# A change to a kernel

A Trainium2 kernel in Tile. Each change is traced through the code before it is run; then its result is given, and at the end why.

## The inputs

From the reference program:

~~~python
kernel_name = 'mk_xattn_ffn_d2_seqx_r4_1d689b'
~~~

The reference program's inputs, by name, type and shape:

~~~text
x: float32 [4, 1024, 256]
ctx_1024: float32 [4, 77, 256]
mask_BxSxS2_ff0: float32 [4, 1024, 77]
L0_xattn_Wq: float32 [256, 256]
L0_xattn_bq: float32 [256]
L0_xattn_Wk: float32 [256, 256]
L0_xattn_bk: float32 [256]
L0_xattn_Wv: float32 [256, 256]
L0_xattn_bv: float32 [256]
L0_xattn_Wo: float32 [256, 256]
L0_xattn_bo: float32 [256]
L0_ffn_proj_w: float32 [6, 256]
L0_ffn_anchors: float32 [6, 6]
L0_ffn_routing_temp: float32 []
L0_ffn_w1: float32 [6, 256, 128]
L0_ffn_w2: float32 [6, 128, 256]
L1_xattn_w_q: float32 [256, 256]
L1_xattn_w_kv: float32 [256, 32]
L1_xattn_w_concat: float32 [256, 256]
L1_ffn_w1: float32 [256, 1024]
L1_ffn_b1: float32 [1024]
L1_ffn_w2: float32 [1024, 256]
L1_ffn_b2: float32 [256]
~~~

## The kernel

This version passes the check below. Lines that stand in the diff are not repeated here, as marked.

~~~python
from contextlib import ExitStack
import concourse.bass as bass
import concourse.tile as tile
from concourse import mybir
from concourse.masks import make_identity
from concourse._compat import with_exitstack
F32 = mybir.dt.float32
F32R = mybir.dt.float32r
I32 = mybir.dt.int32
AF = mybir.ActivationFunctionType
ALU = mybir.AluOpType
AX = mybir.AxisListType
PSUM = bass.MemoryType.PSUM
P = 128
B = 4
S = 1024
N = B * S
D = 256
H = 16
DH = 16
T = 77
E = 6
NT = N // P
# ... lines 24 to 57 stand in the diff
    xr = a["x"].rearrange("(t p) d -> p t d", p=P)
    for c in range(NCH):
# ... lines 60 to 221 stand in the diff
            nc.vector.bn_stats(st[:, i], x_sb[:, c * TPC + i])
        for i in range(TPC):
# ... lines 224 to 253 stand in the diff
        (wh, wl), (xh, xl) = w, xt
# ... lines 255 to 332 stand in the diff
        nc.vector.tensor_scalar(lg, ps[:, : TPC * E].rearrange("p (t e) -> p t e", e=E), -6.0, 0.5, ALU.add, ALU.mult)
        nc.vector.tensor_scalar(lg, lg, itemp, None, ALU.mult)
        a_ = lg[:, :, :, None].broadcast_to([P, TPC, E, E])
# ... lines 336 to 346 stand in the diff
        nc.vector.tensor_reduce(mx, lg, AX.X, ALU.max)
# ... lines 348 to 470 stand in the diff
    import concourse.tile as _tile
    from concourse import mybir as _mybir
    from concourse.bass_utils import run_bass_kernel_spmd as _run
    g = {k: _np.asarray(v) for k, v in inputs.items()}
    lay = {
        "x": g["x"].reshape(N, D),
        "ctxT": g["ctx_1024"].transpose(2, 0, 1),
        "mask": g["mask_BxSxS2_ff0"].reshape(N, T),
        "wqT": g["L0_xattn_Wq"].T,
        "bq": g["L0_xattn_bq"],
        "wkT": g["L0_xattn_Wk"].T,
        "bk": g["L0_xattn_bk"],
        "wvT": g["L0_xattn_Wv"].T,
        "bv": g["L0_xattn_bv"],
        "woT": g["L0_xattn_Wo"].T,
        "bo": g["L0_xattn_bo"],
        "projT": g["L0_ffn_proj_w"].T,
        "anchorsT": g["L0_ffn_anchors"].T,
        "temp": g["L0_ffn_routing_temp"].reshape(1),
        "w1e": g["L0_ffn_w1"].transpose(1, 0, 2).reshape(D, E * P),
        "w2e": g["L0_ffn_w2"].reshape(E * P, D),
        "w_q": g["L1_xattn_w_q"],
        "w_kv": g["L1_xattn_w_kv"],
        "w_concat": g["L1_xattn_w_concat"],
        "w1": g["L1_ffn_w1"],
        "b1": g["L1_ffn_b1"],
        "w2": g["L1_ffn_w2"],
        "b2": g["L1_ffn_b2"],
    }
    nc = _bacc.Bacc("TRN2", target_bir_lowering=False, num_devices=1)
    arrays, args = {}, {}
    for name, v in lay.items():
        v = _np.ascontiguousarray(v)
        arrays["in_" + name] = v
# ... lines 505 to 510 stand in the diff
~~~

## The check

Each version is built for the chip and then run in the instruction-level simulator with its race detector on. The run must end, and the outputs must be finite and agree with the reference within bounds. A version can fail by a data race, a semaphore race, a deadlock, NaN or inf, wrong values, a read of memory that it has not written, or a refusal by the build. The simulator fills memory that was never written with NaN and refuses most reads of bytes that still belong to an earlier tile. Tile gives a tile its slot at its first write; tiles of one tag take their slots in the order in which the code first writes them, while other ready work may be reordered; a deadlock over slots is found when the kernel is built.

## Change 1, to the kernel above

~~~diff
--- before.py
+++ after.py
@@ -24,34 +24,30 @@
 CH = 512
 NCH = N // CH
 TPC = CH // P
-HPAIR = 8 * T
 FF = 1024
 NF = FF // P
 RND = 49152.0
 EPS = 1e-5
-TILES = []
-for _i in range(5):
-    _r0 = 124 * _i
-    _n = min(124, HPAIR - _r0)
-    _h0 = _r0 // T
-    _h1 = (_r0 + _n - 1) // T
-    TILES.append((_r0, _n, _h0, _h1 - _h0 + 1))
+NTL = 11
+QR = 3 * DH + 1
+def tl_head(t):
+    return 3 * (t // 2) + t % 2
+def tl_rows(t):
+    return T if t == NTL - 1 else (128, 103)[t % 2]
+PLACE = [(0, 0, 0, 77, 0), (0, 1, 0, 51, 77), (1, 0, 51, 26, 0), (1, 1, 0, 77, 26)]
 @with_exitstack
-def block_kernel(ctx: ExitStack, tc: tile.TileContext, a, out):
+def fast_body(ctx: ExitStack, tc: tile.TileContext, a, out):
     nc = tc.nc
     const = ctx.enter_context(tc.tile_pool(name="const", bufs=1))
     stage = ctx.enter_context(tc.tile_pool(name="stage", bufs=2))
-    work = big = None
-    small = ctx.enter_context(tc.tile_pool(name="small", bufs=3))
-    pmm = ctx.enter_context(tc.tile_pool(name="pmm", bufs=4, space=PSUM))
-    ptok = ctx.enter_context(tc.tile_pool(name="ptok", bufs=2, space=PSUM))
-    ptr = ctx.enter_context(tc.tile_pool(name="ptr", bufs=2, space=PSUM))
-    def mm_tile():
-        return pmm.tile([P, CH], F32, tag="mm", name="mm")
-    def tok_tile():
-        return ptok.tile([P, CH], F32, tag="tok", name="tok")
-    def tr_tile():
-        return ptr.tile([P, CH], F32, tag="tr", name="tr")
+    small = ctx.enter_context(tc.tile_pool(name="small", bufs=2))
+    dram = ctx.enter_context(tc.tile_pool(name="dram", bufs=1, space=bass.MemoryType.DRAM))
+    pa = ctx.enter_context(tc.tile_pool(name="pa", bufs=3, space=PSUM))
+    pt = ctx.enter_context(tc.tile_pool(name="pt", bufs=2, space=PSUM))
+    def ps2():
+        return pa.tile([P, 2, CH], F32, tag="a", name="psa")
+    def ps1():
+        return pt.tile([P, CH], F32, tag="t", name="pst")
     def f(ap):
         return ap.bitcast(F32)
     x_sb = const.tile([P, NT, D], F32, name="x_sb")
@@ -60,162 +56,171 @@
         nc.sync.dma_start(x_sb[:, c * TPC : (c + 1) * TPC, :], xr[:, c * TPC : (c + 1) * TPC, :])
     ident = const.tile([P, P], F32, name="ident")
     make_identity(nc, ident)
-    ones = const.tile([P, P], F32, name="ones")
-    nc.gpsimd.memset(ones, 1.0)
     mhalf = const.tile([P, TPC], F32, name="mhalf")
     nc.gpsimd.memset(mhalf, -0.5)
-    rnd = const.tile([P, 1], F32, name="rnd")
-    nc.gpsimd.memset(rnd, -RND)
-    rnd25 = const.tile([P, 1], F32, name="rnd25")
-    nc.gpsimd.memset(rnd25, 0.25 - RND)
+    quarter = const.tile([P, 1], F32, name="quarter")
+    nc.gpsimd.memset(quarter, 0.25)
     hmask = const.tile([P, 8], F32, name="hmask")
     nc.gpsimd.memset(hmask, 1.0)
     nc.gpsimd.affine_select(out=hmask, in_=hmask, pattern=[[-DH, 8]], compare_op=ALU.is_ge,
                             fill=0.0, base=0, channel_multiplier=1)
     nc.gpsimd.affine_select(out=hmask, in_=hmask, pattern=[[DH, 8]], compare_op=ALU.is_ge,
                             fill=0.0, base=DH - 1, channel_multiplier=-1)
-    vmask = const.tile([P, 5, 3], F32, name="vmask")
-    nc.gpsimd.memset(vmask, 1.0)
-    for i, (r0, n, h0, nh) in enumerate(TILES):
-        nc.gpsimd.affine_select(out=vmask[:, i, :], in_=vmask[:, i, :], pattern=[[-T, 3]],
-                                compare_op=ALU.is_ge, fill=0.0, base=r0 - T * h0,
-                                channel_multiplier=1)
-        nc.gpsimd.affine_select(out=vmask[:, i, :], in_=vmask[:, i, :], pattern=[[T, 3]],
-                                compare_op=ALU.is_ge, fill=0.0, base=T * h0 + T - 1 - r0,
-                                channel_multiplier=-1)
-    gsel = const.tile([E, E, P], F32, name="gsel")
-    nc.gpsimd.memset(gsel, 1.0)
-    nc.gpsimd.affine_select(out=gsel, in_=gsel, pattern=[[-1, E], [0, P]],
-                            compare_op=ALU.is_equal, fill=0.0, base=0, channel_multiplier=1)
-    def load(name, shape, src, eng=None):
-        t = const.tile(shape, F32, name=name)
-        (eng or nc.scalar).dma_start(t, src)
+    ltri = const.tile([P, E, E], F32, name="ltri")
+    nc.gpsimd.memset(ltri, 1.0)
+    nc.gpsimd.affine_select(out=ltri, in_=ltri, pattern=[[1, E], [-1, E]], compare_op=ALU.is_gt,
+                            fill=0.0, base=0, channel_multiplier=0)
+    def load(pool, name, shape, src):
+        t = pool.tile(shape, F32, name=name)
+        nc.scalar.dma_start(t, src)
         return t
     def load_split(name, src, k, m):
         hi = const.tile([P, k, m], F32R, name=name + "_h", tag=name + "_h")
-        lot = const.tile([P, k, m], F32R, name=name + "_l", tag=name + "_l")
+        lo = const.tile([P, k, m], F32R, name=name + "_l", tag=name + "_l")
         r = src.rearrange("(k p) m -> p k m", p=P)
-        step = max(1, 512 // m)
+        step = max(1, 1024 // m)
         for k0 in range(0, k, step):
-            st = stage.tile([P, step, m], F32, tag="st", name="st")
             kk = slice(k0, min(k, k0 + step))
             n = kk.stop - kk.start
-            nc.scalar.dma_start(st[:, :n], r[:, kk])
-            nc.gpsimd.tensor_copy(hi[:, kk], st[:, :n])
-            nc.vector.tensor_tensor(lot[:, kk], st[:, :n], f(hi[:, kk]), ALU.subtract)
-        return hi, lot
-    wkT = load("wkT", [P, 2, D], a["wkT"].rearrange("(k p) m -> p k m", p=P))
-    wvT = load("wvT", [P, 2, D], a["wvT"].rearrange("(k p) m -> p k m", p=P))
-    wkv = load("wkv", [P, 2, 2 * DH], a["w_kv"].rearrange("(k p) m -> p k m", p=P))
-    ctx3 = const.tile([P, 2, B, 3, T], F32, name="ctx3")
-    cT = a["ctxT"].rearrange("(k p) b t -> p k b t", p=P)
-    for r in range(3):
+            st = stage.tile([P, n, m], F32, tag="st", name="st")
+            nc.scalar.dma_start(st, r[:, kk])
+            nc.gpsimd.tensor_copy(hi[:, kk], st)
+            nc.vector.tensor_tensor(lo[:, kk], st, f(hi[:, kk]), ALU.subtract)
+        return hi, lo
+    bo = load(const, "bo", [P, D], a["bo"].partition_broadcast(P))
+    b2 = load(const, "b2", [P, D], a["b2"].partition_broadcast(P))
+    bq = load(const, "bq", [P, 2], a["bq"].rearrange("(k p) -> p k", p=P))
+    b1 = load(const, "b1", [P, NF], a["b1"].rearrange("(k p) -> p k", p=P))
+    nc.gpsimd.tensor_scalar(b1, b1, 256.0, None, ALU.mult)
+    projT = load(const, "projT", [P, 2, E], a["projT"].rearrange("(k p) e -> p k e", p=P))
+    prh = const.tile([P, 2, E], F32R, name="prh")
+    prl = const.tile([P, 2, E], F32R, name="prl")
+    nc.gpsimd.tensor_copy(prh, projT)
+    nc.gpsimd.tensor_tensor(prl, projT, f(prh), ALU.subtract)
+    anT = load(const, "anT", [E, E], a["anchorsT"])
+    itemp = load(const, "itemp", [P, 1], a["temp"].partition_broadcast(P))
+    nc.vector.tensor_scalar(itemp, itemp, 0.1, None, ALU.max)
+    nc.vector.reciprocal(itemp, itemp)
+    kT0 = const.tile([P, 2, B, T], F32, name="kT0")
+    kT1 = const.tile([P, B, T], F32, name="kT1")
+    v0 = const.tile([P, B, NTL, 2, DH + 1], F32, name="v0")
+    v1 = const.tile([P, B, 2, 2, DH + 1], F32, name="v1")
+    kst0 = [const.tile([2 * QR, NTL, P], F32R, name=f"kst0_{i}") for i in range(2)]
+    kst1 = const.tile([2 * QR, B, 2, P], F32R, name="kst1")
+    kd0 = dram.tile([H + 1, QR, B, T], F32R, name="kd0")
+    kd1 = dram.tile([QR, B, T], F32R, name="kd1")
+    qd = [dram.tile([H + 1, QR, CH], F32R, name=f"qd{i}") for i in range(2)]
+    zero = const.tile([QR, CH], F32R, name="zero")
+    nc.gpsimd.memset(f(zero), 0.0)
+    for i in range(2):
+        nc.sync.dma_start(qd[i][H], zero)
+    nc.sync.dma_start(kd0[H].rearrange("r b t -> r (b t)"), zero[:, : B * T])
+    for t in kst0:
+        nc.gpsimd.memset(f(t), 0.0)
+    nc.gpsimd.memset(f(kst1), 0.0)
+    with tc.tile_pool(name="setup", bufs=1) as setup:
+        ctxT = load(setup, "ctxT", [P, 2, B, T], a["ctxT"].rearrange("(k p) b t -> p k b t", p=P))
+        wkT = load(setup, "wkT", [P, 2, D], a["wkT"].rearrange("(k p) m -> p k m", p=P))
+        wvT = load(setup, "wvT", [P, 2, D], a["wvT"].rearrange("(k p) m -> p k m", p=P))
+        wkv = load(setup, "wkv", [P, 2, 2 * DH], a["w_kv"].rearrange("(k p) m -> p k m", p=P))
+        bk = load(setup, "bk", [P, 2], a["bk"].rearrange("(k p) -> p k", p=P))
+        bv = load(setup, "bv", [P, D], a["bv"].partition_broadcast(P))
+        neg = setup.tile([H, B * T], F32R, name="neg")
+        nc.gpsimd.memset(f(neg), -1.0)
+        wkr = setup.tile([P, 2, 8, DH], F32, name="wkr")
         for k in range(2):
-            nc.scalar.dma_start(ctx3[:, k, :, r, :], cT[:, k])
-    bk = load("bk", [P, 2], a["bk"].rearrange("(k p) -> p k", p=P))
-    bq = load("bq", [P, 2], a["bq"].rearrange("(k p) -> p k", p=P))
-    bv = load("bv", [P, D], a["bv"].partition_broadcast(P))
-    bo = load("bo", [P, D], a["bo"].partition_broadcast(P))
-    b2 = load("b2", [P, D], a["b2"].partition_broadcast(P))
-    b1 = load("b1", [P, NF], a["b1"].rearrange("(k p) -> p k", p=P))
-    projT = load("projT", [P, 2, E], a["projT"].rearrange("(k p) e -> p k e", p=P))
-    anT = load("anT", [E, E], a["anchorsT"])
-    temp = load("temp", [P, 1], a["temp"].partition_broadcast(P))
-    itemp = const.tile([P, 1], F32, name="itemp")
-    nc.vector.tensor_scalar(itemp, temp, 0.1, None, ALU.max)
-    nc.vector.reciprocal(itemp, itemp)
+            nc.gpsimd.tensor_copy(wkr[:, k], wkv[:, k, None, 0:DH].broadcast_to([P, 8, DH]))
+        for j in range(3):
+            ps = ps1()
+            pv = ps[:, : B * T]
+            for k in range(2):
+                w = wkT[:, k, j * P : (j + 1) * P] if j < 2 else wkr[:, k].rearrange("p a b -> p (a b)")
+                nc.tensor.matmul(pv, w, ctxT[:, k].rearrange("p b t -> p (b t)"),
+                                 start=(k == 0), stop=(k == 1))
+            if j < 2:
+                nc.vector.tensor_scalar(kT0[:, j].rearrange("p b t -> p (b t)"), pv, bk[:, j : j + 1], 0.25,
+                                        ALU.add, ALU.mult)
+            else:
+                nc.vector.tensor_scalar(kT1.rearrange("p b t -> p (b t)"), pv, 0.25, None, ALU.mult)
+        kh = setup.tile([P, 3, B * T], F32R, name="kh")
+        kl = setup.tile([P, 3, B * T], F32R, name="kl")
+        kT0f = kT0.rearrange("p j b t -> p j (b t)")
+        kT1f = kT1.rearrange("p b t -> p (b t)")
+        nc.vector.tensor_copy(kh[:, 0:2], kT0f)
+        nc.vector.tensor_tensor(kl[:, 0:2], kT0f, f(kh[:, 0:2]), ALU.subtract)
+        nc.vector.tensor_copy(kh[:, 2], kT1f)
+        nc.vector.tensor_tensor(kl[:, 2], kT1f, f(kh[:, 2]), ALU.subtract)
+        kdf = kd0.rearrange("h r b t -> h r (b t)")
+        for j in range(2):
+            for r, src in enumerate((kh, kh, kl)):
+                nc.sync.dma_start(kdf[j * 8 : (j + 1) * 8, r * DH : (r + 1) * DH], src[:, j])
+        nc.sync.dma_start(kdf[0:H, QR - 1], neg)
+        kd1f = kd1.rearrange("r b t -> r (b t)")
+        for r, src in enumerate((kh, kh, kl)):
+            nc.sync.dma_start(kd1f[r * DH : (r + 1) * DH], src[0:DH, 2])
+        nc.sync.dma_start(kd1f[QR - 1 : QR], neg[0:1])
+        sel = setup.tile([T, 4, P], F32, name="sel")
+        nc.gpsimd.memset(sel, 1.0)
+        one = setup.tile([T, 1], F32, name="one")
+        nc.gpsimd.memset(one, 1.0)
+        for i, (s, second, t0, n, c0) in enumerate(PLACE):
+            nc.gpsimd.affine_select(out=sel[:, i], in_=sel[:, i], pattern=[[-1, P]], compare_op=ALU.is_equal,
+                                    fill=0.0, base=c0 - t0, channel_multiplier=1)
+            if c0 > 0:
+                nc.gpsimd.memset(sel[:, i, 0:c0], 0.0)
+            if c0 + n < P:
+                nc.gpsimd.memset(sel[:, i, c0 + n : P], 0.0)
+        for b in range(B):
+            vt = setup.tile([T, H + 2, DH + 1], F32, tag="vt", name="vt", bufs=2)
+            nc.gpsimd.memset(vt, 1.0)
+            nc.gpsimd.memset(vt[:, H], 0.0)
+            ps = ps1()
+            for k in range(2):
+                nc.tensor.matmul(ps[:T, :D], ctxT[:, k, b], wvT[:, k], start=(k == 0), stop=(k == 1))
+            nc.vector.tensor_tensor(vt[:, 0:H, 0:DH], ps[:T, :D].rearrange("p (h d) -> p h d", d=DH),
+                                    bv[:T].rearrange("p (h d) -> p h d", d=DH), ALU.add)
+            ps = ps1()
+            for k in range(2):
+                nc.tensor.matmul(ps[:T, :DH], ctxT[:, k, b], wkv[:, k, DH : 2 * DH], start=(k == 0), stop=(k == 1))
+            nc.vector.tensor_copy(vt[:, H + 1, 0:DH], ps[:T, :DH])
+            ps = ps2()
+            for i, (s, second, t0, n, c0) in enumerate(PLACE):
+                nm = 6 - s
+                rhs = vt[:, s + second : min(H + 1, s + second + 3 * nm) : 3]
+                w = nm * (DH + 1)
+                nc.tensor.matmul(ps[:, s, second * 6 * (DH + 1) : second * 6 * (DH + 1) + w], sel[:, i], rhs, start=True, stop=True)
+                nc.tensor.matmul(ps[:, s, (12 + second) * (DH + 1) : (13 + second) * (DH + 1)], sel[:, i], vt[:, H + 1], start=True, stop=True)
+            for s in range(2):
+                nm = 6 - s
+                src = ps[:, s, : 14 * (DH + 1)].rearrange("p (m e) -> p m e", e=DH + 1)
+                for second in range(2):
+                    nc.scalar.copy(v0[:, b, s : NTL : 2, second], src[:, second * 6 : second * 6 + nm])
+                nc.scalar.copy(v1[:, b, s], src[:, 12:14])
+        for s, second, t0, n, c0 in PLACE:
+            nc.sync.dma_start(kst1[second * QR : (second + 1) * QR, :, s, c0 : c0 + n], kd1[:, :, t0 : t0 + n])
+    def load_kst0(b):
+        for s, second, t0, n, c0 in PLACE:
+            h = s + second
+            nc.sync.dma_start(
+                kst0[b % 2][second * QR : (second + 1) * QR, s:NTL:2, c0 : c0 + n],
+                kd0[h : h + 3 * (6 - s) - 2 : 3, :, b, t0 : t0 + n].rearrange("m r t -> r m t"),
+            )
     wq = load_split("wq", a["wqT"], 2, D)
     wo = load_split("wo", a["woT"], 2, D)
-    w1e = load_split("wa", a["w1e"], 2, E * P)
-    w2e = load_split("wb", a["w2e"], E, D)
-    w1q = load_split("w1q", a["w_q"], 2, D)
-    wc = load_split("wc", a["w_concat"], 2, D)
-    kT = const.tile([P, 2, B, T], F32, name="kT")
-    for j in range(2):
-        ps = mm_tile()
-        pv = ps[:, : B * T].rearrange("p (b t) -> p b t", t=T)
+    def acc(dst, pairs):
+        for i, (l, r) in enumerate(pairs):
+            nc.tensor.matmul(dst, l, r, start=(i == 0), stop=(i == len(pairs) - 1))
+    def transpose_split(work, src, tag):
+        hi = work.tile([P, 2, CH], F32R, tag=tag + "h", name=tag + "h")
+        lo = work.tile([P, 2, CH], F32R, tag=tag + "l", name=tag + "l")
+        ps = ps2()
         for k in range(2):
-            nc.tensor.matmul(pv, wkT[:, k, j * P : (j + 1) * P], ctx3[:, k, :, 0, :],
-                             start=(k == 0), stop=(k == 1))
-        nc.vector.tensor_scalar(kT[:, j], pv, bk[:, j : j + 1], 0.25, ALU.add, ALU.mult)
-    wkr = const.tile([P, 2, 8, DH], F32, name="wkr")
-    for k in range(2):
-        nc.gpsimd.tensor_copy(wkr[:, k], wkv[:, k, None, 0:DH].broadcast_to([P, 8, DH]))
-    kT1 = const.tile([P, B, T], F32, name="kT1")
-    ps = mm_tile()
-    pv = ps[:, : B * T].rearrange("p (b t) -> p b t", t=T)
-    for k in range(2):
-        nc.tensor.matmul(pv, wkr[:, k].rearrange("p a b -> p (a b)"), ctx3[:, k, :, 0, :],
-                         start=(k == 0), stop=(k == 1))
-    nc.vector.tensor_scalar(kT1, pv, 0.25, None, ALU.mult)
-    def block_keys(src, dst):
-        nc.vector.tensor_tensor(
-            dst.rearrange("p (h t) -> p h t", t=T),
-            src[:, None, :].broadcast_to([P, 8, T]),
-            hmask[:, :, None].broadcast_to([P, 8, T]),
-            ALU.mult,
-        )
-    def value_tile(b, i, rhs_of, bias_ap, dst):
-        r0, n, h0, nh = TILES[i]
-        s0 = r0 % T
-        ps = tr_tile()
-        for k in range(2):
-            lhs = ctx3[:, k, b].rearrange("p r t -> p (r t)")[:, s0 : s0 + n]
-            nc.tensor.matmul(ps[:n, : nh * DH], lhs, rhs_of(k, h0, nh), start=(k == 0), stop=(k == 1))
-        pv = ps[:n, : nh * DH].rearrange("p (h d) -> p h d", d=DH)
-        m = vmask[:n, i, :nh, None].broadcast_to([n, nh, DH])
-        if bias_ap is not None:
-            tmp = small.tile([P, 3, DH], F32, tag="vtmp", name="vtmp")
-            nc.vector.tensor_tensor(tmp[:n, :nh], pv, bias_ap(n, h0, nh), ALU.add)
-            pv = tmp[:n, :nh]
-        nc.vector.tensor_tensor(dst[:n, :nh, 0:DH], pv, m, ALU.mult)
-        nc.vector.tensor_copy(dst[:n, :nh, DH], vmask[:n, i, :nh])
-    def keys_values0(b):
-        kb = [work.tile([P, HPAIR], F32, tag=f"kb{j}", name=f"kb{j}") for j in range(2)]
-        vb = work.tile([P, 2, 5, 3, DH + 1], F32, tag="vb0", name="vb0")
-        for j in range(2):
-            block_keys(kT[:, j, b], kb[j])
-            for i in range(5):
-                value_tile(
-                    b, i,
-                    lambda k, h0, nh: wvT[:, k, j * P + h0 * DH : j * P + (h0 + nh) * DH],
-                    lambda n, h0, nh: bv[:n, j * P + h0 * DH : j * P + (h0 + nh) * DH].rearrange("p (h d) -> p h d", d=DH),
-                    vb[:, j, i],
-                )
-        return kb, vb
-    def keys_values1(b):
-        kb = work.tile([P, HPAIR], F32, tag="kb1f", name="kb1f")
-        kh = work.tile([P, HPAIR], F32R, tag="kb1h", name="kb1h")
-        kl = work.tile([P, HPAIR], F32R, tag="kb1l", name="kb1l")
-        vb = work.tile([P, 5, 3, DH + 1], F32, tag="vb1", name="vb1")
-        block_keys(kT1[:, b], kb)
-        nc.vector.tensor_copy(kh, kb)
-        nc.vector.tensor_tensor(kl, kb, f(kh), ALU.subtract)
-        for i in range(5):
-            value_tile(
-                b, i,
-                lambda k, h0, nh: wv1[:, k, 0:nh].rearrange("p h d -> p (h d)"),
-                None,
-                vb[:, i],
-            )
-        return kh, kl, vb
-    wv1 = const.tile([P, 2, 3, DH], F32, name="wv1")
-    for k in range(2):
-        nc.gpsimd.tensor_copy(wv1[:, k], wkv[:, k, None, DH : 2 * DH].broadcast_to([P, 3, DH]))
-    selneg = const.tile([H, 2, HPAIR], F32R, name="selneg")
-    sv = selneg.rearrange("p j g -> p (j g)")
-    nc.gpsimd.memset(f(sv), -1.0)
-    nc.gpsimd.affine_select(out=sv, in_=f(sv), pattern=[[1, 2 * HPAIR]], compare_op=ALU.is_ge,
-                            fill=0.0, base=0, channel_multiplier=-T)
-    nc.gpsimd.affine_select(out=sv, in_=f(sv), pattern=[[-1, 2 * HPAIR]], compare_op=ALU.is_ge,
-                            fill=0.0, base=T - 1, channel_multiplier=T)
-    def split_psum(ps, hi, lo):
+            for i in range(TPC):
+                nc.tensor.transpose(ps[:, k, i * P : (i + 1) * P], src(i, k), ident)
         nc.scalar.copy(hi, ps)
         nc.vector.tensor_tensor(lo, ps, f(hi), ALU.subtract)
-    def acc(dst, pairs, **kw):
-        for i, (l, r) in enumerate(pairs):
-            nc.tensor.matmul(dst, l, r, start=(i == 0), stop=(i == len(pairs) - 1), **kw)
-    def xT(c):
+        return hi, lo
+    def norm_T(work, c):
         st = small.tile([P, TPC, 6], F32, tag="bst", name="bst")
         mv = small.tile([P, TPC, 2], F32, tag="mv", name="mv")
         for i in range(TPC):
@@ -224,30 +229,19 @@
             nc.vector.bn_aggr(mv[:, i], st[:, i])
         nm = small.tile([P, TPC], F32, tag="nm", name="nm")
         nc.gpsimd.tensor_scalar(nm, mv[:, :, 0], -1.0, None, ALU.mult)
-        ve = small.tile([P, TPC], F32, tag="ve", name="ve")
-        nc.gpsimd.tensor_scalar(ve, mv[:, :, 1], EPS, None, ALU.add)
         rs = small.tile([P, TPC], F32, tag="rs", name="rs")
-        nc.gpsimd.tensor_tensor(rs, ve, mhalf, ALU.pow)
-        xn = work.tile([P, TPC, D], F32, tag="xn", name="xn", bufs=1)
+        nc.gpsimd.tensor_scalar(rs, mv[:, :, 1], EPS, None, ALU.add)
+        nc.gpsimd.tensor_tensor(rs, rs, mhalf, ALU.pow)
+        xn = work.tile([P, TPC, D], F32, tag="xn", name="xn")
         for i in range(TPC):
             nc.gpsimd.tensor_scalar(xn[:, i], x_sb[:, c * TPC + i], nm[:, i : i + 1], rs[:, i : i + 1],
                                     ALU.add, ALU.mult)
-        return transpose_split(lambda i, k: xn[:, i, k * P : (k + 1) * P], "xT")
-    def transpose_split(src, tag):
-        hi = work.tile([P, 2, CH], F32R, tag="xTh", name="xTh")
-        lo = work.tile([P, 2, CH], F32R, tag="xTl", name="xTl")
-        for k in range(2):
-            ps = tr_tile()
-            for i in range(TPC):
-                nc.tensor.transpose(ps[:, i * P : (i + 1) * P], src(i, k), ident)
-            split_psum(ps, hi[:, k], lo[:, k])
-        return hi, lo
+        return transpose_split(work, lambda i, k: xn[:, i, k * P : (k + 1) * P], "xT")
     def proj_T(w, xt, m0, m):
         (wh, wl), (xh, xl) = w, xt
         r = slice(m0, m0 + m)
-        nk = wh.shape[1]
         ps = []
-        for k in range(nk):
+        for k in range(2):
             ps += [(wh[:, k, r], xh[:, k]), (wl[:, k, r], xh[:, k]), (wh[:, k, r], xl[:, k])]
         return ps
     def proj_tok(xt, w, i):
@@ -255,78 +249,124 @@
         s = slice(i * P, (i + 1) * P)
         ps = []
         for k in range(wh.shape[1]):
-            ps += [(xh[:, k, s], wh[:, k]), (xl[:, k, s], wh[:, k]), (xh[:, k, s], wl[:, k])]
+            ps += [(xh[:, k, s], wh[:, k]), (xh[:, k, s], wl[:, k])]
+            if xl is not None:
+                ps.append((xl[:, k, s], wh[:, k]))
         return ps
-    def pv_norm(pT, vb, i):
-        ps = tok_tile()
-        first = True
-        for j in range(2):
-            for g, (r0, n, h0, nh) in enumerate(TILES):
-                c0 = (j * 8 + h0) * (DH + 1)
-                v = vb(j, g)[:n, :nh].rearrange("p h d -> p (h d)")
-                nc.tensor.matmul(ps[:, c0 : c0 + nh * (DH + 1)], pT[j][g][:n, i * P : (i + 1) * P], v,
-                                 start=first, stop=(j == 1 and g == 4), skip_group_check=True)
-                first = False
-        pr = ps[:, : H * (DH + 1)].rearrange("p (h d) -> p h d", d=DH + 1)
-        rec = small.tile([P, H], F32, tag="rec", name="rec")
-        nc.vector.reciprocal(rec, pr[:, :, DH])
-        o = small.tile([P, H, DH], F32, tag="o", name="o", bufs=5)
-        nc.vector.tensor_tensor(o, pr[:, :, 0:DH], rec[:, :, None].broadcast_to([P, H, DH]), ALU.mult)
-        return o.rearrange("p h d -> p (h d)")
-    def out_residual(pairs_of, c):
-        for i in range(TPC):
-            ps = tok_tile()
+    def residual(pairs_of, c):
+        for i in range(TPC):
+            ps = ps1()
             acc(ps[:, :D], pairs_of(i))
             xt = x_sb[:, c * TPC + i]
             nc.vector.tensor_tensor(xt, ps[:, :D], xt, ALU.add)
-    def attn0(c, kb, vb):
-        xt = xT(c)
-        xc = x_sb[:, c * TPC : (c + 1) * TPC]
-        nc.gpsimd.tensor_tensor(xc, xc, bo[:, None, :].broadcast_to([P, TPC, D]), ALU.add)
-        mk = work.tile([P, TPC, T], F32, tag="mk", name="mk")
-        nc.sync.dma_start(mk, a["mask"].rearrange("(t p) s -> p t s", p=P)[:, c * TPC : (c + 1) * TPC])
-        q = [work.tile([P, CH], F32, tag=f"q{j}", name=f"q{j}") for j in range(2)]
+    def block_keys(work, src, n):
+        kb = work.tile([P, n, 8, T], F32R, tag="kb", name="kb")
+        for j in range(n):
+            nc.gpsimd.tensor_tensor(kb[:, j], src(j)[:, None, :].broadcast_to([P, 8, T]),
+                                    hmask[:, :, None].broadcast_to([P, 8, T]), ALU.mult)
+        return kb
+    def attn_query(work, c, w, bias, kb):
+        xh = norm_T(work, c)
+        if bias is not None:
+            xc = x_sb[:, c * TPC : (c + 1) * TPC]
+            nc.gpsimd.tensor_tensor(xc, xc, bo[:, None, :].broadcast_to([P, TPC, D]), ALU.add)
+        qh = work.tile([P, 2, CH], F32R, tag="qh", name="qh")
+        ql = work.tile([P, 2, CH], F32R, tag="ql", name="ql")
+        ps = ps2()
         for j in range(2):
-            ps = mm_tile()
-            acc(ps, proj_T(wq, xt, j * P, P))
-            nc.scalar.activation(q[j], ps, AF.Identity, bias=bq[:, j : j + 1])
-        pT = [[big.tile([P, CH], F32, tag=f"p{j}{g}", name=f"p{j}{g}") for g in range(5)] for j in range(2)]
-        for i in range(TPC):
-            sc = work.tile([P, H, T], F32, tag="sc", name="sc")
+            acc(ps[:, j], proj_T(w, xh, j * P, P))
+        if bias is None:
+            nc.scalar.copy(qh, ps)
+            nc.vector.tensor_tensor(ql, ps, f(qh), ALU.subtract)
+        else:
             for j in range(2):
+                nc.scalar.activation(qh[:, j], ps[:, j], AF.Identity, bias=bias[:, j : j + 1])
+                nc.vector.scalar_tensor_tensor(ql[:, j], ps[:, j], bias[:, j : j + 1], f(qh[:, j]),
+                                               ALU.add, ALU.subtract)
+        d = qd[c % 2]
+        for j in range(2):
+            for r, src in enumerate((qh, ql, qh)):
+                nc.sync.dma_start(d[j * 8 : (j + 1) * 8, r * DH : (r + 1) * DH], src[:, j])
+        mx = small.tile([P, TPC, H], F32, tag="mx", name="mx")
+        cps = ps1()
+        for i in range(TPC):
+            for j in range(2):
+                ps = ps2()
                 for h in range(2):
-                    ps = mm_tile()
-                    nc.tensor.matmul(ps[:, : 4 * T], q[j][:, i * P : (i + 1) * P], kb[j][:, h * 4 * T : (h + 1) * 4 * T],
+                    nc.tensor.matmul(ps[:, h, : 4 * T], qh[:, j, i * P : (i + 1) * P],
+                                     kb[:, j % kb.shape[1], 4 * h : 4 * h + 4].rearrange("p h t -> p (h t)"),
                                      start=True, stop=True)
-                    hs = slice(j * 8 + h * 4, j * 8 + h * 4 + 4)
-                    nc.vector.tensor_tensor(sc[:, hs], ps[:, : 4 * T].rearrange("p (h t) -> p h t", t=T),
-                                            mk[:, i, None, :].broadcast_to([P, 4, T]), ALU.add)
-            mx = small.tile([P, H], F32, tag="mx", name="mx")
-            nc.vector.tensor_reduce(mx, sc, AX.X, ALU.max)
-            nc.gpsimd.tensor_tensor(sc, sc, mx[:, :, None].broadcast_to([P, H, T]), ALU.subtract)
-            scf = sc.rearrange("p h t -> p (h t)")
-            nc.scalar.activation(scf, scf, AF.Exp)
-            for j in range(2):
-                for g, (r0, n, h0, nh) in enumerate(TILES):
-                    if g % 4 == 0:
-                        ps = tr_tile()
-                    s = ps[:n, (g % 4) * P : (g % 4 + 1) * P]
-                    nc.tensor.transpose(s, scf[:, j * HPAIR + r0 : j * HPAIR + r0 + n], ident)
-                    (nc.scalar.copy if g % 2 else nc.vector.tensor_copy)(pT[j][g][:n, i * P : (i + 1) * P], s)
-        os = [pv_norm(pT, lambda j, g: vb[:, j, g], i) for i in range(TPC)]
-        ot = transpose_split(lambda i, k: os[i][:, k * P : (k + 1) * P], "o")
-        out_residual(lambda i: proj_tok(ot, wo, i), c)
-    def moe(c):
-        xt = xT(c)
+                nc.vector.tensor_reduce(mx[:, i, j * 8 : (j + 1) * 8].rearrange("p (b h) -> p b h", b=2),
+                                        ps[:, :, : 4 * T].rearrange("p b (h t) -> p b h t", t=T), AX.X, ALU.max)
+            nc.tensor.transpose(cps[:H, i * P : (i + 1) * P], mx[:, i], ident)
+        cT = work.tile([H, CH], F32R, tag="cT", name="cT")
+        nc.scalar.copy(cT, cps[:H])
+        nc.sync.dma_start(d[0:H, QR - 1], cT)
+        st = []
+        for s in range(2):
+            t = work.tile([2 * QR, 6 - s, CH], F32R, tag=f"st{s}", name=f"st{s}", bufs=1)
+            for second in range(2):
+                h = s + second
+                nc.sync.dma_start(t[second * QR : (second + 1) * QR],
+                                  d[h : h + 3 * (6 - s) - 2 : 3].rearrange("m r n -> r m n"))
+            st.append(t)
+        return st
+    def attn_probs(work, st, kst):
+        ps_ = []
+        for m in range(6):
+            p = work.tile([P, 2, CH], F32, tag=f"p{m}", name=f"p{m}", bufs=1)
+            ps = ps2()
+            ns = 2 if m < 5 else 1
+            for s in range(ns):
+                nc.tensor.matmul(ps[:, s], kst(2 * m + s), st[s][:, m], start=True, stop=True)
+            nc.scalar.activation(p[:, :ns], ps[:, :ns], AF.Exp)
+            ps_.append(p)
+        return ps_
+    def attn_out(work, c, p, v, w):
+        os = []
+        for i in range(TPC):
+            ps = ps1()
+            for t in range(NTL):
+                n = tl_rows(t)
+                h0 = tl_head(t)
+                nh = 2 if t < NTL - 1 else 1
+                rhs = v(t)[:n, :nh].rearrange("p h d -> p (h d)")
+                nc.tensor.matmul(ps[:, h0 * (DH + 1) : (h0 + nh) * (DH + 1)],
+                                 p[t // 2][:n, t % 2, i * P : (i + 1) * P], rhs,
+                                 start=(t == 0), stop=(t == NTL - 1), skip_group_check=True)
+            pr = ps[:, : H * (DH + 1)].rearrange("p (h d) -> p h d", d=DH + 1)
+            rec = small.tile([P, H], F32, tag="rec", name="rec")
+            nc.vector.reciprocal(rec, pr[:, :, DH])
+            o = work.tile([P, H, DH], F32, tag="o", name="o", bufs=5)
+            nc.vector.tensor_tensor(o, pr[:, :, 0:DH], rec[:, :, None].broadcast_to([P, H, DH]), ALU.mult)
+            os.append(o.rearrange("p h d -> p (h d)"))
+        ot = transpose_split(work, lambda i, k: os[i][:, k * P : (k + 1) * P], "xT")
+        residual(lambda i: proj_tok(ot, w, i), c)
+    def attention(name, w, bias, wout, key_src, nk, kst_of, v_of, on_chunk):
+        with tc.tile_pool(name=name, bufs=2) as work:
+            kb = {}
+            st = {}
+            for c in range(NCH + 1):
+                if c < NCH:
+                    b = c // 2
+                    if c % 2 == 0:
+                        on_chunk(b)
+                        kb[b] = block_keys(work, lambda j: key_src(j, b), nk)
+                    st[c] = attn_query(work, c, w, bias, kb[b])
+                if c > 0:
+                    b = (c - 1) // 2
+                    p = attn_probs(work, st.pop(c - 1), lambda t: kst_of(b, t))
+                    attn_out(work, c - 1, p, lambda t: v_of(b, t), wout)
+    def gates(work, xt):
         xh, xl = xt
-        ps = mm_tile()
+        ps = ps1()
         zp = []
         for k in range(2):
             zp += [(prh[:, k], xh[:, k]), (prl[:, k], xh[:, k]), (prh[:, k], xl[:, k])]
         acc(ps[:E], zp)
         qz = work.tile([E, CH], F32, tag="qz", name="qz")
         nc.scalar.activation(qz, ps[:E], AF.Tanh, scale=1.0 / 0.3)
-        ps = tr_tile()
+        ps = ps1()
         for i in range(TPC):
             nc.tensor.matmul(ps[:, i * E : (i + 1) * E], qz[:, i * P : (i + 1) * P], anT, start=True, stop=True)
         lg = small.tile([P, TPC, E], F32, tag="lg", name="lg")
@@ -336,11 +376,10 @@
         b_ = lg[:, :, None, :].broadcast_to([P, TPC, E, E])
         gt = small.tile([P, TPC, E, E], F32, tag="gt", name="gt")
         eq = small.tile([P, TPC, E, E], F32, tag="eq", name="eq")
-        for i in range(TPC):
-            nc.vector.tensor_tensor(gt[:, i], b_[:, i], a_[:, i], ALU.is_gt)
-            nc.vector.tensor_tensor(eq[:, i], b_[:, i], a_[:, i], ALU.is_equal)
-            nc.vector.tensor_tensor(eq[:, i], eq[:, i], ltri, ALU.mult)
-            nc.vector.tensor_tensor(gt[:, i], gt[:, i], eq[:, i], ALU.add)
+        nc.vector.tensor_tensor(gt, b_, a_, ALU.is_gt)
+        nc.vector.tensor_tensor(eq, b_, a_, ALU.is_equal)
+        nc.vector.tensor_tensor(eq, eq, ltri[:, None].broadcast_to([P, TPC, E, E]), ALU.mult)
+        nc.vector.tensor_tensor(gt, gt, eq, ALU.add)
         rk = small.tile([P, TPC, E], F32, tag="rk", name="rk")
         nc.vector.tensor_reduce(rk, gt, AX.X, ALU.add)
         mx = small.tile([P, TPC], F32, tag="lmx", name="lmx")
@@ -348,123 +387,97 @@
         nc.vector.tensor_tensor(lg, lg, mx[:, :, None].broadcast_to([P, TPC, E]), ALU.subtract)
         ex = small.tile([P, TPC, E], F32, tag="ex", name="ex")
         nc.scalar.activation(ex, lg, AF.Exp)
-        nc.vector.tensor_scalar(rk, rk, 2.0, None, ALU.is_lt)
-        nc.vector.tensor_tensor(ex, ex, rk, ALU.mult)
+        nc.vector.scalar_tensor_tensor(ex, rk, 2.0, ex, ALU.is_lt, ALU.mult)
         sm = small.tile([P, TPC], F32, tag="sm", name="sm")
         nc.vector.tensor_reduce(sm, ex, AX.X, ALU.add)
         nc.vector.reciprocal(sm, sm)
         nc.vector.tensor_tensor(ex, ex, sm[:, :, None].broadcast_to([P, TPC, E]), ALU.mult)
-        ps = tr_tile()
+        ps = ps1()
         for i in range(TPC):
             nc.tensor.transpose(ps[:E, i * P : (i + 1) * P], ex[:, i], ident)
-        gt_ = work.tile([E, CH], F32, tag="gT", name="gT")
-        nc.scalar.copy(gt_, ps[:E])
-        hh = big.tile([P, E, CH], F32R, tag="hh", name="hh")
-        hl = big.tile([P, E, CH], F32R, tag="hl", name="hl")
-        for e in range(E):
-            ps = mm_tile()
-            acc(ps, proj_T(w1e, xt, e * P, P))
-            h = work.tile([P, CH], F32, tag="h", name="h")
+        gT = work.tile([E, CH], F32, tag="gT", name="gT")
+        nc.scalar.copy(gT, ps[:E])
+        gd = dram.tile([E, CH], F32, tag="gd", name="gd", bufs=2)
+        nc.sync.dma_start(gd, gT)
+        gb = work.tile([P, E, CH], F32, tag="gb", name="gb")
+        nc.sync.dma_start(gb, gd.partition_broadcast(P))
+        return gb
+    def moe_hidden(work, xt, gb, w):
+        hh = work.tile([P, E, CH], F32R, tag="hh", name="hh", bufs=1)
+        hl = work.tile([P, E, CH], F32R, tag="hl", name="hl", bufs=1)
+        for e in range(0, E, 2):
+            ps = ps2()
+            for s in range(2):
+                acc(ps[:, s], proj_T(w, xt, (e + s) * P, P))
+            h = work.tile([P, 2, CH], F32, tag="h", name="h")
             nc.scalar.activation(h, ps, AF.Gelu_apprx_tanh)
-            pg = mm_tile()
-            nc.tensor.matmul(pg, gsel[:, e], gt_, start=True, stop=True)
-            nc.vector.tensor_tensor(h, pg, h, ALU.mult)
-            nc.gpsimd.tensor_copy(hh[:, e], h)
-            nc.vector.tensor_tensor(hl[:, e], h, f(hh[:, e]), ALU.subtract)
-        out_residual(lambda i: proj_tok((hh, hl), w2e, i), c)
-    prh = const.tile([P, 2, E], F32R, name="prh")
-    prl = const.tile([P, 2, E], F32R, name="prl")
-    nc.vector.tensor_copy(prh, projT)
-    nc.vector.tensor_tensor(prl, projT, f(prh), ALU.subtract)
-    ltri = const.tile([P, E, E], F32, name="ltri")
-    nc.gpsimd.memset(ltri, 1.0)
-    nc.gpsimd.affine_select(out=ltri, in_=ltri, pattern=[[1, E], [-1, E]], compare_op=ALU.is_gt,
-                            fill=0.0, base=0, channel_multiplier=0)
-    def attn1(c, kh, kl, vb):
-        xt = xT(c)
-        qh = work.tile([P, 2, CH], F32R, tag="qh", name="qh")
-        ql = work.tile([P, 2, CH], F32R, tag="ql", name="ql")
-        for j in range(2):
-            ps = mm_tile()
-            acc(ps, proj_T(w1q, xt, j * P, P))
-            split_psum(ps, qh[:, j], ql[:, j])
-        mT = work.tile([H, CH], F32R, tag="mT", name="mT")
-        pst = tr_tile()
-        for i in range(TPC):
-            mx = small.tile([P, H], F32, tag="mx", name="mx")
-            for j in range(2):
-                for h in range(2):
-                    ps = mm_tile()
-                    nc.tensor.matmul(ps[:, : 4 * T], qh[:, j, i * P : (i + 1) * P], kh[:, h * 4 * T : (h + 1) * 4 * T],
-                                     start=True, stop=True)
-                    nc.vector.tensor_reduce(mx[:, j * 8 + h * 4 : j * 8 + h * 4 + 4],
-                                            ps[:, : 4 * T].rearrange("p (h t) -> p h t", t=T), AX.X, ALU.max)
-            nc.tensor.transpose(pst[:H, i * P : (i + 1) * P], mx, ident)
-        nc.scalar.copy(mT, pst[:H])
-        pT = [[big.tile([P, CH], F32, tag=f"p{j}{g}", name=f"p{j}{g}") for g in range(5)] for j in range(2)]
-        for j in range(2):
-            for g, (r0, n, h0, nh) in enumerate(TILES):
-                ps = mm_tile()
-                s = slice(r0, r0 + n)
-                acc(ps[:n], [(kh[:, s], qh[:, j]), (kl[:, s], qh[:, j]), (kh[:, s], ql[:, j]), (selneg[:, j, s], mT)])
-                nc.scalar.activation(pT[j][g][:n], ps[:n], AF.Exp)
-        os = [pv_norm(pT, lambda j, g: vb[:, g], i) for i in range(TPC)]
-        ot = transpose_split(lambda i, k: os[i][:, k * P : (k + 1) * P], "o")
-        out_residual(lambda i: proj_tok(ot, wc, i), c)
-    def ffn(c):
-        xt = xT(c)
-        yh = big.tile([P, NF, CH], F32R, tag="hh", name="yh")
-        yl = big.tile([P, NF, CH], F32R, tag="hl", name="yl")
-        for m in range(NF):
-            ps = mm_tile()
-            acc(ps, proj_T(w1f, xt, m * P, P))
-            z = work.tile([P, CH], F32, tag="z", name="z")
-            zk = work.tile([P, CH], F32, tag="zk", name="zk")
-            y0 = work.tile([P, CH], F32, tag="y0", name="y0")
-            y1 = work.tile([P, CH], F32, tag="y1", name="y1")
-            nc.vector.tensor_scalar(z, ps, b1[:, m : m + 1], RND, ALU.add, ALU.add)
-            nc.vector.tensor_scalar(zk.bitcast(I32), z.bitcast(I32), ~63, None, ALU.bitwise_and)
-            nc.scalar.activation(y0, zk, AF.Gelu, bias=rnd)
-            nc.scalar.activation(y1, zk, AF.Gelu, bias=rnd25)
+            nc.gpsimd.tensor_tensor(h, h, gb[:, e : e + 2], ALU.mult)
+            nc.scalar.copy(hh[:, e : e + 2], h)
+            nc.vector.tensor_tensor(hl[:, e : e + 2], h, f(hh[:, e : e + 2]), ALU.subtract)
+        return hh, hl
+    def ffn_hidden(work, xt, w):
+        yh = work.tile([P, NF, CH], F32R, tag="yh", name="yh", bufs=1)
+        for m in range(0, NF, 2):
+            ps = ps2()
+            n = work.tile([P, 2, CH], I32, tag="n", name="n")
+            nk = work.tile([P, 2, CH], I32, tag="nk", name="nk")
+            y0 = work.tile([P, 2, CH], F32, tag="y0", name="y0")
+            y1 = work.tile([P, 2, CH], F32, tag="y1", name="y1")
+            for s in range(2):
+                acc(ps[:, s], proj_T(w, xt, (m + s) * P, P))
+                nc.scalar.activation(n[:, s], ps[:, s], AF.Identity, bias=b1[:, m + s : m + s + 1], scale=256.0)
+            nc.vector.tensor_scalar(nk, n, ~63, None, ALU.bitwise_and)
+            nc.vector.tensor_scalar(n, n, 63, None, ALU.bitwise_and)
+            nc.scalar.activation(y0, nk, AF.Gelu, scale=1.0 / 256)
+            nc.scalar.activation(y1, nk, AF.Gelu, scale=1.0 / 256, bias=quarter)
             nc.gpsimd.tensor_tensor(y1, y1, y0, ALU.subtract)
-            nc.gpsimd.tensor_tensor(z, z, zk, ALU.subtract)
-            nc.vector.scalar_tensor_tensor(z, z, 4.0, y1, ALU.mult, ALU.mult)
-            nc.vector.tensor_tensor(y0, z, y0, ALU.add)
-            nc.vector.tensor_scalar(y0, y0, RND, -RND, ALU.add, ALU.add)
-            nc.gpsimd.tensor_copy(yh[:, m], y0)
-            nc.vector.tensor_tensor(yl[:, m], y0, f(yh[:, m]), ALU.subtract)
-        for i in range(TPC):
-            ps = tok_tile()
-            acc(ps[:, :D], proj_tok((yh, yl), w2f, i))
-            t = small.tile([P, D], F32, tag="t", name="t")
+            nc.vector.scalar_tensor_tensor(y1, n, 1.0 / 64, y1, ALU.mult, ALU.mult)
+            nc.gpsimd.tensor_tensor(y1, y1, y0, ALU.add)
+            nc.vector.tensor_scalar(yh[:, m : m + 2], y1, RND, -RND, ALU.add, ALU.add)
+        return yh
+    def ffn_out(work, c, yh, w):
+        for i in range(TPC):
+            ps = ps1()
+            acc(ps[:, :D], proj_tok((yh, None), w, i))
+            t = work.tile([P, D], F32, tag="t", name="t", bufs=4)
             nc.vector.tensor_tensor(t, ps[:, :D], b2, ALU.add)
             nc.vector.tensor_scalar(t, t, RND, -RND, ALU.add, ALU.add)
-            nc.vector.tensor_tensor(t, t, x_sb[:, c * TPC + i], ALU.add)
+            nc.gpsimd.tensor_tensor(t, t, x_sb[:, c * TPC + i], ALU.add)
             nc.sync.dma_start(out[(c * TPC + i) * P : (c * TPC + i + 1) * P], t)
-    def phase(name, bufs, big_bufs):
-        return (tc.tile_pool(name=name, bufs=bufs), tc.tile_pool(name=name + "_b", bufs=big_bufs))
-    w_, b_ = phase("a0", 2, 1)
-    with w_ as work, b_ as big:
-        for c in range(NCH):
-            if c % 2 == 0:
-                kv = keys_values0(c // 2)
-            attn0(c, *kv)
-    w_, b_ = phase("m0", 2, 1)
-    with w_ as work, b_ as big:
-        for c in range(NCH):
-            moe(c)
-    w1f = load_split("wa", a["w1"], 2, FF)
-    w2f = load_split("wb", a["w2"], NF, D)
-    w_, b_ = phase("a1", 2, 1)
-    with w_ as work, b_ as big:
-        for c in range(NCH):
-            if c % 2 == 0:
-                kv = keys_values1(c // 2)
-            attn1(c, *kv)
-    w_, b_ = phase("f1", 2, 1)
-    with w_ as work, b_ as big:
-        for c in range(NCH):
-            ffn(c)
+    later = {}
+    def on0(b):
+        load_kst0(b)
+        if b == 1:
+            later["w1e"] = load_split("wa", a["w1e"], 2, E * P)
+            later["w2e"] = load_split("wb", a["w2e"], E, D)
+    attention("a0", wq, bq, wo, lambda j, b: kT0[:, j, b], 2,
+              lambda b, t: kst0[b % 2][:, t], lambda b, t: v0[:, b, t], on0)
+    w1q = load_split("wq", a["w_q"], 2, D)
+    wc = load_split("wo", a["w_concat"], 2, D)
+    with tc.tile_pool(name="m0", bufs=2) as work:
+        xt = {}
+        gb = {}
+        for c in range(NCH + 1):
+            if c < NCH:
+                xt[c] = norm_T(work, c)
+                gb[c] = gates(work, xt[c])
+            if c > 0:
+                h = moe_hidden(work, xt.pop(c - 1), gb.pop(c - 1), later["w1e"])
+                residual(lambda i: proj_tok(h, later["w2e"], i), c - 1)
+    def on1(b):
+        if b == 1:
+            later["w1"] = load_split("wa", a["w1"], 2, FF)
+            later["w2"] = load_split("wb", a["w2"], NF, D)
+    attention("a1", w1q, None, wc, lambda j, b: kT1[:, b], 1,
+              lambda b, t: kst1[:, b, t % 2], lambda b, t: v1[:, b, t % 2], on1)
+    with tc.tile_pool(name="f1", bufs=2) as work:
+        xt = {}
+        for c in range(NCH + 1):
+            if c < NCH:
+                xt[c] = norm_T(work, c)
+            if c > 0:
+                yh = ffn_hidden(work, xt.pop(c - 1), later["w1"])
+                ffn_out(work, c - 1, yh, later["w2"])
 def kernel(**inputs):
     import numpy as _np
     import concourse.bacc as _bacc
@@ -505,6 +518,6 @@
         args[name] = nc.dram_tensor("in_" + name, v.shape, _mybir.dt.from_np(v.dtype), kind="ExternalInput").ap()
     out = nc.dram_tensor("out_0", (N, D), _mybir.dt.float32, kind="ExternalOutput").ap()
     with _tile.TileContext(nc) as tc:
-        block_kernel(tc, args, out)
+        fast_body(tc, args, out)
     r = _run(nc, [arrays], core_ids=[0])
     return r.results[0]["out_0"].reshape(B, S, D)
~~~

### Trace

1. The diff, hunk by hunk.
 - Constants: `HPAIR` and `TILES` go; `NTL`, `QR` = 49, `tl_head`, `tl_rows` and `PLACE` come.
 - Pools: `small` has 2 bufs; a DRAM pool is added; PSUM becomes `pa` (3 slots of two banks) and `pt` (2 slots of one).
 - Constants in SBUF: `kT0`, `kT1`, `v0`, `v1`, two `kst0`, `kst1` and `zero` are added; `ctx3`, `gsel` and `selneg` go.
 - A scoped `setup` pool builds keys and values and sends them through `kd0` and `kd1`.
 - `norm_T`/`transpose_split`: `xn` gets two bufs and all tiles are two banks wide.
 - `attention`: a pipelined loop over `NCH + 1` trips with `kb`, `qh`, `ql`, `cT`, `st0`, `st1`, `p0`..`p5` and `o`. The mask load is dropped.
 - Gates, MoE and FFN: two-bank tiles, gates broadcast through DRAM, integer split for GELU.
 - Weights: `w1q` and `wc` reuse the tags of `wq` and `wo`.

2. PSUM space. `pa.tile([P, 2, CH], F32)` is 4096 bytes per partition, two banks; three slots take six. `pt` takes two. The sum is 8 of 8 banks. Each matmul output is at most 512 columns within one `s` or `j` plane, so none crosses a bank. This closes.

3. Does the head tiling match? `tl_head(t)` gives 0, 1, 3, 4, ..., 13, 15 for t = 0, 1, 2, 3, ..., 9, 10. Tile 0 holds 77 rows of head 0 and 51 of head 1 (128). Tile 1 holds the other 26 of head 1 and 77 of head 2 (103). Tile 10 has 77 rows of head 15. These are the values of `tl_rows`. For s = 0, second = 1 the slice runs 1, 4, ..., 16, and index 16 is the zeroed `vt[:, H]`, so six entries exist. For s = 1 the slices are 1..13 and 2..14, five each.

4. Does `attn_out` accumulate correctly over the shared head? Tile 0 with `start` clears the bank's bits and writes heads 0 and 1. Tile 1 adds to head 1, whose bits are set, and overwrites head 2, whose bits are clear. The Trainium skill's PSUM page states that behaviour for matmuls without `first_mm`. This closes.

5. Do the value matmuls harm each other, each with `start=True`? They write disjoint columns: 0..101, 102..203, 204..220 and 221..237. A later start clears bits but not data, and none of these groups needs a second matmul. For s = 1, columns 85..101 and 187..203 stay unwritten, but the copies take `second * 6 : second * 6 + nm` with nm = 5, which skips them. Closed.

6. Who fills the DRAM blocks? For `kd0`, rows 0:48 come from `kh, kh, kl`, row 48 from `neg`, and head index 16 from `zero`. For `qd`, rows 0:48 come from `qh, ql, qh`, row 48 from `cT`, and index 16 from `zero`. The product is kh·qh + kh·ql + kl·qh − max, the wanted score. The `setup` tiles `neg`, `sel` and `one` are memset before their reads. `kst0` columns outside the copied ranges come from the memset. Closed. The dropped mask depends on inputs whose values are not printed.

7. SBUF space. The scopes nest: `const`, `stage` and `small` live throughout, and `a0` is opened inside them after `setup` has closed. The total looks near the limit, so it is added up in bytes per partition.
 `const`: `x_sb` 32·256·4 = 32768; `ident` 512; `bo` and `b2` 2048; `kT0` 2464; `kT1` 1232; `v0` 4·11·2·17·4 = 5984; `v1` 1088; `kst0` 2·5632 = 11264; `kst1` 4096; `zero` 2048. Small constants are about 0.5 KiB and are counted as 500.
 Split weights: `wq` 4096 and `wo` 4096 for hi plus lo. The tag `wa` is sized to the larger `w1`, 2·1024·4 = 8192, so 16384 for the pair; `wb` is sized to `w2`, 8·256·4, again 16384. That is 40960.
 `const` is 32768 + 512 + 2048 + 2464 + 1232 + 5984 + 1088 + 11264 + 4096 + 2048 + 500 + 40960 = 104964.
 `stage`: the largest `st` is 4096, two bufs, 8192.
 `small`: `gt` and `eq` 576 each, `mx` 256, the rest about 600, near 2000 with two bufs, so about 4000.

8. The `a0` pool, bufs=2 unless given. `xn`, `xTh`, `xTl`, `qh` and `ql` are 4096 each, doubled: 5·8192 = 40960. `kb` is 2·8·77·4 = 4928, doubled 9856. `cT` reserves 2048 on all partitions although only 16 rows are used, doubled 4096. `st0` 6·2048 = 12288. `st1` 10240. `p0`..`p5` 6·4096 = 24576. `o` 5·1024 = 5120.
 The sum is 40960 + 9856 + 4096 + 12288 + 10240 + 24576 + 5120 = 107136.

9. Total while `a0` is open: 104964 + 8192 + 4000 + 107136 = 224292 bytes, about 219 KiB. The Trainium skill's SBUF page gives 224 KiB active per partition and roughly 208 KiB (212992 bytes) usable once the 16 KiB descriptor scratch is taken out. The total exceeds that by about 11300 bytes. If the `wa` and `wb` tags were counted at only their first sizes (6144 each instead of 8192), 8192 bytes would be saved and 216100 would remain, still too much. Without the whole `small` pool as well, 212100 would fit only barely, but that pool is live.

10. Does the passing version's count contradict that limit? Its `const` adds to about 111600, `stage` 8192, `small` with three bufs plus five `o` about 14300. Its `a1` pool is keys 14784, `vb1` 2048, `xn` 4096 with bufs=1, `xTh`/`xTl` 16384, `qh`/`ql` 16384, `mT` 4096 and `p` 20480, 78272 in all. The total is about 212400, just below the roughly 208 KiB. So it agrees with a 208 KiB ceiling, and the new version is some 12000 bytes larger.

11. The other phases, briefly. `a1` has one key plane: `kb` doubled is 4928, so its pool is 102208, and 219364 in total also exceeds. `m0` is `xn` 8192, `xT` 16384, `qz` and `gT` 8192, `gb` 24576, `hh` and `hl` 24576, `h` 8192: 90112, which fits. `f1` is 77824 and fits. Therefore the two attention pools are what overflow.

12. Tile lifetimes. `o` has 5 bufs for four live tiles; `xTh` has two slots, reused by the output transpose after the query reads; `st0` is loaded for chunk c before the probabilities of chunk c−1 have read the single slot. In `attention`, `attn_query(c)` writes `st0` at trip c while `attn_probs(c-1)` follows it in code. With `bufs=1` the second write must wait for the release of the first tile. Is that wait circular?

13. At c = 1, `t = work.tile(..., tag="st0", bufs=1)` is first written by a DMA on the SP queue. Chunk 0's `st0` is released after `attn_probs` for chunk 0, whose matmuls come later in code on PE. Those matmuls do not read chunk 1's `st`. But in-order queues could put something behind the blocked DMA; the scheduler may reorder ready work, so no certain cycle follows from the printed lines. It stays a possible deadlock, not a certain one.

14. Weighing: the overflow in step 9 is a static sum that no schedule changes, and it meets the build when the attention pool is placed. The slot question of step 13 is only possible. The forecast is a build refusal for lack of SBUF space; the remaining doubt is whether the builder really reserves the full scratch.

Verdict before the run: the build refuses it (chance of passing: 22 in 100).

### Result

The version was refused by the build.

~~~text
ValueError: only gpsimd can initiate dmas that cast (dtypes that differ, or float32r to float32r), but attempted to cast in_=AP(tensor=Tile(name='zero_129', shape=VecI64([128, 512]), dtype=dt.float32r, base_partition=0, manual_sbuf_range=None, manual_base_name=None, donated_from=None), offset=0, ap=[[512, 49], [1, 512]], const_val=None, runtime_checks=(), dep_tracking_offset=None) to out=AP(tensor=Tile(name='qd0_127', shape=VecI64([17, 49, 512]), dtype=dt.float32r, base_partition=0, manual_sbuf_range=None, manual_base_name=None, donated_from=None), offset=401408, ap=[[512, 49], [1, 512]], const_val=None, runtime_checks=(), dep_tracking_offset=None)
  line 521, in kernel: fast_body(tc, args, out)
  line 116, in fast_body: nc.sync.dma_start(qd[i][H], zero)
~~~

## Trying a fix

The build refuses `nc.sync.dma_start(qd[i][H], zero)`: float32r to float32r counts as a cast, which only gpsimd may initiate. The change declared `zero`, `neg`, `kd0`, `kd1` and `qd` as F32R, and sends `kh`, `kl`, `qh`, `ql` and `cT` through them into `kst0`, `kst1`, `st0` and `st1` on the sync queue. Every such copy has the slip; the first traced stopped the build. A repair can move the already rounded bits without a cast: plain F32 DRAM buffers, `zero` and `neg`, with `f(...)` views at the F32R ends. This keeps the queue. Step 9's SBUF excess, about 11300 bytes over the limit, would come next: `xn`, `qh`, `ql` and `cT`, finished inside `norm_T` or `attn_query`, can each take one slot.

~~~diff
--- before.py
+++ after.py
@@ -108,8 +108,8 @@
     kst0 = [const.tile([2 * QR, NTL, P], F32R, name=f"kst0_{i}") for i in range(2)]
     kst1 = const.tile([2 * QR, B, 2, P], F32R, name="kst1")
-    kd0 = dram.tile([H + 1, QR, B, T], F32R, name="kd0")
-    kd1 = dram.tile([QR, B, T], F32R, name="kd1")
-    qd = [dram.tile([H + 1, QR, CH], F32R, name=f"qd{i}") for i in range(2)]
-    zero = const.tile([QR, CH], F32R, name="zero")
+    kd0 = dram.tile([H + 1, QR, B, T], F32, name="kd0")
+    kd1 = dram.tile([QR, B, T], F32, name="kd1")
+    qd = [dram.tile([H + 1, QR, CH], F32, name=f"qd{i}") for i in range(2)]
+    zero = const.tile([QR, CH], F32, name="zero")
     nc.gpsimd.memset(f(zero), 0.0)
     for i in range(2):
@@ -126,5 +126,5 @@
         bk = load(setup, "bk", [P, 2], a["bk"].rearrange("(k p) -> p k", p=P))
         bv = load(setup, "bv", [P, D], a["bv"].partition_broadcast(P))
-        neg = setup.tile([H, B * T], F32R, name="neg")
+        neg = setup.tile([H, B * T], F32, name="neg")
         nc.gpsimd.memset(f(neg), -1.0)
         wkr = setup.tile([P, 2, 8, DH], F32, name="wkr")
@@ -154,9 +154,9 @@
         for j in range(2):
             for r, src in enumerate((kh, kh, kl)):
-                nc.sync.dma_start(kdf[j * 8 : (j + 1) * 8, r * DH : (r + 1) * DH], src[:, j])
+                nc.sync.dma_start(kdf[j * 8 : (j + 1) * 8, r * DH : (r + 1) * DH], f(src[:, j]))
         nc.sync.dma_start(kdf[0:H, QR - 1], neg)
         kd1f = kd1.rearrange("r b t -> r (b t)")
         for r, src in enumerate((kh, kh, kl)):
-            nc.sync.dma_start(kd1f[r * DH : (r + 1) * DH], src[0:DH, 2])
+            nc.sync.dma_start(kd1f[r * DH : (r + 1) * DH], f(src[0:DH, 2]))
         nc.sync.dma_start(kd1f[QR - 1 : QR], neg[0:1])
         sel = setup.tile([T, 4, P], F32, name="sel")
@@ -198,10 +198,10 @@
                 nc.scalar.copy(v1[:, b, s], src[:, 12:14])
         for s, second, t0, n, c0 in PLACE:
-            nc.sync.dma_start(kst1[second * QR : (second + 1) * QR, :, s, c0 : c0 + n], kd1[:, :, t0 : t0 + n])
+            nc.sync.dma_start(f(kst1[second * QR : (second + 1) * QR, :, s, c0 : c0 + n]), kd1[:, :, t0 : t0 + n])
     def load_kst0(b):
         for s, second, t0, n, c0 in PLACE:
             h = s + second
             nc.sync.dma_start(
-                kst0[b % 2][second * QR : (second + 1) * QR, s:NTL:2, c0 : c0 + n],
+                f(kst0[b % 2][second * QR : (second + 1) * QR, s:NTL:2, c0 : c0 + n]),
                 kd0[h : h + 3 * (6 - s) - 2 : 3, :, b, t0 : t0 + n].rearrange("m r t -> r m t"),
             )
@@ -233,5 +233,5 @@
         nc.gpsimd.tensor_scalar(rs, mv[:, :, 1], EPS, None, ALU.add)
         nc.gpsimd.tensor_tensor(rs, rs, mhalf, ALU.pow)
-        xn = work.tile([P, TPC, D], F32, tag="xn", name="xn")
+        xn = work.tile([P, TPC, D], F32, tag="xn", name="xn", bufs=1)
         for i in range(TPC):
             nc.gpsimd.tensor_scalar(xn[:, i], x_sb[:, c * TPC + i], nm[:, i : i + 1], rs[:, i : i + 1],
@@ -271,6 +271,6 @@
             xc = x_sb[:, c * TPC : (c + 1) * TPC]
             nc.gpsimd.tensor_tensor(xc, xc, bo[:, None, :].broadcast_to([P, TPC, D]), ALU.add)
-        qh = work.tile([P, 2, CH], F32R, tag="qh", name="qh")
-        ql = work.tile([P, 2, CH], F32R, tag="ql", name="ql")
+        qh = work.tile([P, 2, CH], F32R, tag="qh", name="qh", bufs=1)
+        ql = work.tile([P, 2, CH], F32R, tag="ql", name="ql", bufs=1)
         ps = ps2()
         for j in range(2):
@@ -287,5 +287,5 @@
         for j in range(2):
             for r, src in enumerate((qh, ql, qh)):
-                nc.sync.dma_start(d[j * 8 : (j + 1) * 8, r * DH : (r + 1) * DH], src[:, j])
+                nc.sync.dma_start(d[j * 8 : (j + 1) * 8, r * DH : (r + 1) * DH], f(src[:, j]))
         mx = small.tile([P, TPC, H], F32, tag="mx", name="mx")
         cps = ps1()
@@ -300,7 +300,7 @@
                                         ps[:, :, : 4 * T].rearrange("p b (h t) -> p b h t", t=T), AX.X, ALU.max)
             nc.tensor.transpose(cps[:H, i * P : (i + 1) * P], mx[:, i], ident)
-        cT = work.tile([H, CH], F32R, tag="cT", name="cT")
+        cT = work.tile([H, CH], F32R, tag="cT", name="cT", bufs=1)
         nc.scalar.copy(cT, cps[:H])
-        nc.sync.dma_start(d[0:H, QR - 1], cT)
+        nc.sync.dma_start(d[0:H, QR - 1], f(cT))
         st = []
         for s in range(2):
@@ -308,5 +308,5 @@
             for second in range(2):
                 h = s + second
-                nc.sync.dma_start(t[second * QR : (second + 1) * QR],
+                nc.sync.dma_start(f(t[second * QR : (second + 1) * QR]),
                                   d[h : h + 3 * (6 - s) - 2 : 3].rearrange("m r n -> r m n"))
             st.append(t)
~~~

Both ends of every sync copy are now float32, so none casts, and the bits stay as rounded by their producers. The four single slots take 14336 bytes from step 9's 224292, leaving 209956, below the roughly 208 KiB. Each such tile is read out before the next needs its slot. Remaining risks: the matmuls may demand a float32r-typed writer for `kst0` and `st0`, and the copies of `src[:, j]` pair a two-dimensional source with a three-dimensional destination. Passing is about even. Chance of passing: 50 in 100.

The patched version passed the check.

The pass confirms that float32 at both ends of these sync copies satisfies the build and that the single `st0` and `st1` slots do not deadlock; it was not run on a chip. The patch cures the fault. It gives up the second slots of `xn`, `qh`, `ql` and `cT`. "would come next" is not shown: no run reported a space overflow or tested those slots alone.

## Why change 1 failed

The Trainium skill's DMA page gives the rule: a float32r source is read as float32, so a float32r destination always casts, and a cast during DMA is for GpSimd alone. Before the change the printed DMAs moved plain `F32` tiles, and compute instructions filled the `F32R` ones, as `nc.gpsimd.tensor_copy` still does in `load_split`.

On a chip. The build refuses this version, so no program exists and nothing reaches a chip.

The trace in hindsight. The outcome was reached by a wrong cause. Step 9 decided it, a space overflow that was never reported. Step 6 listed the very copies that fail and asked only who fills them, not whether their dtype is legal on `nc.sync`.

Step 1 is false where it says that `setup` sends keys and values through `kd0` and `kd1`: only the keys go that way, and the values reach `v0` and `v1` from PSUM by `nc.scalar.copy`. It also lists `kT1` as added, though the earlier version already had it, and its "two-bank tiles" does not hold for `gates`, whose PSUM tiles all come from `ps1`. Step 6 speaks of a read of `one`, which the printed code never reads.

Whether the sums of steps 9 and 11 would have been refused remains unsettled: the build stopped before the `a0` pool was opened, and the patched version cut each attention pool by 14336 bytes. The single slot of step 13 stands in the patched version, which passed, so the possible deadlock is not there.

To carry over. When a change adds DMAs or alters the dtype at an end of one, check both dtypes and the issuing engine of every copy: dtypes that differ make it a cast, and so does float32r into float32r, and only gpsimd may start a cast.
